# A change to a kernel

A Trainium2 kernel in Tile for eight cores. Each change is traced through the code before it is run; then its result is given, and at the end why.

## The inputs

From the reference program:

~~~python
kernel_name = 'mk_decoder_postln_d1_seqx_r4_360cb6'
~~~

The reference program's inputs, by name, type and shape, before any split over the cores:

~~~text
x: bfloat16 [16, 256, 512]
ctx_2048: bfloat16 [16, 256, 512]
mask_Bx1x2048_fk1: bfloat16 [16, 1, 512]
L0_attn_W_in_states: bfloat16 [1024, 512]
L0_attn_W_in_gates: bfloat16 [1024, 512]
L0_attn_conv_w: bfloat16 [1024, 4]
L0_attn_conv_b: bfloat16 [1024]
L0_attn_W_dt: bfloat16 [128, 1024]
L0_attn_W_b: bfloat16 [16, 1024]
L0_attn_W_c: bfloat16 [16, 1024]
L0_attn_W_dtproj: bfloat16 [1024, 128]
L0_attn_b_dtproj: bfloat16 [1024]
L0_attn_A_log: bfloat16 [1024, 16]
L0_attn_D: bfloat16 [1024]
L0_attn_W_out: bfloat16 [512, 1024]
L0_xattn_Wq: bfloat16 [256, 256]
L0_xattn_bq: bfloat16 [256]
L0_xattn_Wk: bfloat16 [256, 256]
L0_xattn_bk: bfloat16 [256]
L0_xattn_Wv: bfloat16 [256, 256]
L0_xattn_bv: bfloat16 [256]
L0_ffn_w_gate_up: bfloat16 [4096, 512]
L0_ffn_w_down: bfloat16 [512, 2048]
~~~

## The kernel

This version passes the check below.

~~~python
import contextlib
import numpy as np
import concourse.bass as bass
import concourse.tile as tile
from concourse import mybir
AF = mybir.ActivationFunctionType
ALU = mybir.AluOpType
AX = mybir.AxisListType
BF = mybir.dt.bfloat16
F16 = mybir.dt.float16
F32 = mybir.dt.float32
F32R = mybir.dt.float32r
GROUP = [list(range(8))]
ALL = ("core_a", "core_b", "hbm")
def input_shard_spec():
    return {
        "x": (ALL, None, None),
        "ctx_2048": (ALL, None, None),
        "mask_Bx1x2048_fk1": (ALL, None, None),
        "L0_attn_W_in_gates": (ALL, None),
        "L0_attn_W_out": (None, ALL),
        "L0_ffn_w_gate_up": (ALL, None),
        "L0_ffn_w_down": (None, ALL),
    }
def kernel(tc, ins, outs):
    nc = tc.nc
    V, S, G, T = nc.vector, nc.scalar, nc.gpsimd, nc.tensor
    out = outs[0]
    es = contextlib.ExitStack()
    with es:
        cst = es.enter_context(tc.sbuf_pool(name="cst", bufs=1))
        act = es.enter_context(tc.sbuf_pool(name="act", bufs=1))
        wrk = es.enter_context(tc.sbuf_pool(name="wrk", bufs=2))
        base = es
        psB = base.enter_context(tc.psum_pool(name="psB", bufs=2))
        psY = base.enter_context(tc.psum_pool(name="psY", bufs=1))
        late = contextlib.ExitStack()
        psG = late.enter_context(tc.psum_pool(name="psG", bufs=5))
        def gen():
            return psG.tile([128, 512], F32, name="g", tag="g")
        def genb():
            return psG.tile([128, 1024], BF, name="gb", tag="g")
        def behind(ins, prev):
            tc.add_manual_dep(ins.ins, prev.ins.name, mybir.DependencyInfo(mybir.DependencyClass.NoSync, mybir.DependencyReason.DATA),
                              reason="order")
        rows = cst.tile([64, 128], BF, name="rows")
        V.memset(rows[:], 0.0)
        zero = wrk.tile([128, 512], BF, name="zero", tag="u")
        V.memset(zero[:], 0.0)
        xt = [act.tile([128, 2, 512], BF, name=f"x{b}", tag=f"x{b}") for b in range(2)]
        nc.sync.dma_start(out=xt[0][:], in_=ins["x"][0].rearrange("(j p) f -> p j f", p=128))
        winn = act.tile([128, 8, 512], BF, name="winn", tag="dB1")
        for h in range(2):
            nc.scalar.dma_start(
                out=winn[:, 4 * h:4 * h + 4, :],
                in_=ins["L0_attn_W_in_states"][512 * h:512 * h + 512, :].rearrange("(j p) f -> p j f", p=128))
        convw = cst.tile([128, 8, 4], BF, name="convw")
        nc.sync.dma_start(out=convw[:], in_=ins["L0_attn_conv_w"].rearrange("(j p) k -> p j k", p=128))
        def rowload(r0, n, ap):
            nc.sync.dma_start(out=rows[r0:r0 + n, :], in_=ap)
        rowload(0, 8, ins["L0_attn_conv_b"].rearrange("(r c) -> r c", c=128))
        rowload(8, 8, ins["L0_attn_b_dtproj"].rearrange("(r c) -> r c", c=128))
        rowload(16, 8, ins["L0_attn_D"].rearrange("(r c) -> r c", c=128))
        rowload(24, 2, ins["L0_xattn_bq"].rearrange("(r c) -> r c", c=128))
        rowload(26, 2, ins["L0_xattn_bk"].rearrange("(r c) -> r c", c=128))
        rowload(32, 8, ins["mask_Bx1x2048_fk1"].rearrange("b o (r c) -> (b o r) c", c=128))
        wdtn = act.tile([128, 1024], BF, name="wdtn", tag="wdtn")
        nc.sync.dma_start(out=wdtn[:], in_=ins["L0_attn_W_dt"][:, :])
        wbcn = act.tile([32, 1024], BF, name="wbcn", tag="wbcn")
        nc.sync.dma_start(out=wbcn[0:16, :], in_=ins["L0_attn_W_b"][:, :])
        nc.sync.dma_start(out=wbcn[16:32, :], in_=ins["L0_attn_W_c"][:, :])
        wdpn = act.tile([128, 8, 128], BF, name="wdpn", tag="wdpn")
        nc.sync.dma_start(out=wdpn[:], in_=ins["L0_attn_W_dtproj"].rearrange("(j p) r -> p j r", p=128))
        alog = cst.tile([128, 8, 16], BF, name="alog")
        nc.sync.dma_start(out=alog[:], in_=ins["L0_attn_A_log"].rearrange("(j p) n -> p j n", p=128))
        gatn = act.tile([128, 512], BF, name="gatn", tag="gatn")
        nc.gpsimd.dma_start(out=gatn[:], in_=ins["L0_attn_W_in_gates"][:, :])
        outn = act.tile([128, 4, 128], BF, name="outn")
        nc.gpsimd.dma_start(out=outn[:], in_=ins["L0_attn_W_out"].rearrange("(j p) d -> p j d", p=128))
        gupn = act.tile([128, 4, 512], BF, name="gupn", tag="dt1")
        nc.gpsimd.dma_start(out=gupn[:], in_=ins["L0_ffn_w_gate_up"].rearrange("(j p) c -> p j c", p=128))
        dwnn = act.tile([128, 4, 256], BF, name="dwnn", tag="uT1")
        nc.gpsimd.dma_start(out=dwnn[:], in_=ins["L0_ffn_w_down"].rearrange("(j p) f -> p j f", p=128))
        qkvn = act.tile([128, 3, 2, 256], BF, name="qkvn", tag="z")
        for i, nm in enumerate(("Wq", "Wk", "Wv")):
            nc.gpsimd.dma_start(out=qkvn[:, i], in_=ins["L0_xattn_" + nm].rearrange("(j p) c -> p j c", p=128))
        bvr = cst.tile([1, 256], BF, name="bvr")
        nc.gpsimd.dma_start(out=bvr[:], in_=ins["L0_xattn_bv"].rearrange("(o c) -> o c", o=1))
        ctxt = [act.tile([128, 2, 512], BF, name=f"ctx{b}", tag=f"ctx{b}") for b in range(2)]
        for b in range(2):
            nc.sync.dma_start(out=ctxt[b][:], in_=ins["ctx_2048"][b].rearrange("(j p) f -> p j f", p=128))
        nc.sync.dma_start(out=xt[1][:], in_=ins["x"][1].rearrange("(j p) f -> p j f", p=128))
        ident = cst.tile([128, 128], BF, name="ident")
        G.memset(ident[:], 0.0)
        G.affine_select(out=ident[:], in_=ident[:], compare_op=ALU.not_equal, fill=1.0, base=0, pattern=[[-1, 128]], channel_multiplier=1)
        identh = cst.tile([128, 128], F16, name="identh")
        V.tensor_copy(identh[:], ident[:])
        mhalf = cst.tile([128, 1], F32, name="mhalf")
        V.memset(mhalf[:], -0.5)
        oneb = cst.tile([1, 128], BF, name="oneb")
        V.memset(oneb[:], 1.0)
        par = cst.tile([128, 2], F32, name="par")
        V.tensor_reduce(par[:, 0:1], ident[:].rearrange("p (a two s) -> p two a s", two=2, s=16)[:, 0], AX.XY, ALU.add)
        V.tensor_reduce(par[:, 1:2], ident[:].rearrange("p (a two s) -> p two a s", two=2, s=16)[:, 1], AX.XY, ALU.add)
        warm = gen()
        for _ in range(8):
            T.matmul(warm[:], zero[:, 0:128], zero[:], start=True, stop=True)
        spare = cst.tile([1, 2], F32, name="spare")
        S.activation(spare[:, 0:1], zero[0:1, 0:1], AF.Silu)
        eng = [0]
        def evict(o, i):
            eng[0] += 1
            if eng[0] % 2:
                V.tensor_copy(o, i)
            else:
                S.copy(o, i)
        def xT_of(b, ev):
            xT = wrk.tile([128, 4, 256], BF, name="xT", tag="xT")
            p = genb()
            for k in range(4):
                for j in range(2):
                    T.transpose(p[:, k * 256 + j * 128:k * 256 + j * 128 + 128], xt[b][:, j, k * 128:(k + 1) * 128], ident[:])
            ev(xT[:].rearrange("p k l -> p (k l)"), p[:])
            return xT
        xT0 = xT_of(0, evict)
        winT = act.tile([128, 4, 8, 128], BF, name="winT", tag="winT")
        cwf = cst.tile([128, 8, 4], F32, name="cwf")
        V.tensor_copy(cwf[:], convw[:])
        diagW = act.tile([128, 8, 4, 128], F32R, name="diagW", tag="diagW")
        for h in range(2):
            for k2 in range(2):
                p = genb()
                for kk in range(2):
                    for dt in range(4):
                        T.transpose(p[:, kk * 512 + dt * 128:kk * 512 + dt * 128 + 128],
                                    winn[:, 4 * h + dt, (2 * k2 + kk) * 128:(2 * k2 + kk + 1) * 128], ident[:])
                evict(winT[:, 2 * k2:2 * k2 + 2, 4 * h:4 * h + 4, :].rearrange("p k a b -> p k (a b)"), p[:].rearrange("p (k x) -> p k x", k=2))
        rpb = psG.tile([128, 64], BF, name="rpb", tag="g")
        T.transpose(rpb[:], rows[:], ident[:64, :64])
        cols = cst.tile([128, 64], F32, name="cols")
        V.tensor_copy(cols[:], rpb[:])
        for dt in range(8):
            for k in range(4):
                (V if dt < 5 else G).tensor_scalar(diagW[:, dt, k, :], ident[:], cwf[:, dt, k:k + 1], None, ALU.mult)
        wdtT = act.tile([128, 8, 128], F32R, name="wdtT", tag="wdtT")
        wbcT = cst.tile([128, 8, 32], F32R, name="wbcT")
        wdpT = act.tile([128, 8, 128], F32R, name="wdpT", tag="wdpT")
        negA = cst.tile([128, 8, 16], F32, name="negA")
        diagD = cst.tile([128, 8, 128], BF, name="diagD")
        bkm = cst.tile([128, 2, 2], F32, name="bkm")
        def small_weights():
            p = genb()
            for dt in range(8):
                T.transpose(p[:, dt * 128:dt * 128 + 128], wdtn[:, dt * 128:dt * 128 + 128], ident[:])
            evict(wdtT[:].rearrange("p a b -> p (a b)"), p[:])
            p = genb()
            for dt in range(8):
                T.transpose(p[:, dt * 32:dt * 32 + 32], wbcn[:, dt * 128:dt * 128 + 128], ident[:32, :32])
            evict(wbcT[:].rearrange("p a b -> p (a b)"), p[:, 0:256])
            p = genb()
            for dt in range(8):
                T.transpose(p[:, dt * 128:dt * 128 + 128], wdpn[:, dt, :], ident[:])
            evict(wdpT[:].rearrange("p a b -> p (a b)"), p[:])
        NA = 4
        abuf = [cst.tile([128, 2, 256], F32, name=f"abuf{i}") for i in range(NA)]
        for a in abuf:
            G.memset(a[:, :, 0:1], 0.0)
        acnt = [0]
        cbd = [nc.dram_tensor(f"c_rows{b}", [16, 256], BF) for b in range(2)]
        F, GS = {}, {}
        def front(b, xT, ev, between=None):
            hs = act.tile([128, 8, 256], BF, name=f"hs{b}", tag=f"hs{b}")
            hsf = act.tile([128, 8, 256], F32R, name=f"hsf{b}", tag="hf", bufs=2)
            hps = {}
            def proj(d2):
                hp = wrk.tile([128, 2, 259], F32R, name="hp", tag="hp", bufs=3)
                V.memset(hp[:, :, 0:3].bitcast(F32), 0.0)
                p = gen()
                for h in range(2):
                    for k in range(4):
                        T.matmul(p[:, h * 256:h * 256 + 256], winT[:, k, 2 * d2 + h, :], xT[:, k, :], start=k == 0, stop=k == 3)
                ev(hp[:, :, 3:259], p[:].rearrange("p (a l) -> p a l", a=2))
                hps[d2] = hp
            def conv(d2):
                hp = hps[d2]
                p = gen()
                for h in range(2):
                    for k in range(4):
                        T.matmul(p[:, h * 256:h * 256 + 256], diagW[:, 2 * d2 + h, k, :], hp[:, h, k:k + 256], start=k == 0, stop=k == 3)
                hps[d2] = p
            def silu(d2):
                p = hps[d2]
                for h in range(2):
                    dt = 2 * d2 + h
                    S.activation(hsf[:, dt, :], p[:, h * 256:h * 256 + 256], AF.Silu, bias=cols[:, dt:dt + 1])
            def contract(d2):
                for k in (2 * d2, 2 * d2 + 1):
                    T.matmul(pts[:, 0:256], wdtT[:, k, :], hsf[:, k, :], start=k == 0, stop=k == 7)
                    T.matmul(pbc[0:32, 0:256], wbcT[:, k, :], hsf[:, k, :], start=k == 0, stop=k == 7)
            def narrow(d2):
                G.tensor_copy(hs[:, 2 * d2:2 * d2 + 2, :], hsf[:, 2 * d2:2 * d2 + 2, :].bitcast(F32))
            proj(0)
            yield
            for d2 in range(4):
                if d2 < 3:
                    proj(d2 + 1)
                if d2 == 1 and between:
                    between()
                conv(d2)
                if b == 0:
                    silu(d2)
                    narrow(d2)
                    if d2 == 1:
                        pts, pbc = [psB.tile([128, 512], F32, name=nm, tag="dbu") for nm in ("pts", "pbc")]
                        contract(0)
                    if d2:
                        contract(d2)
                yield
            if b:
                for d2 in range(4):
                    silu(d2)
                for _ in gates(b, xT):
                    pass
                yield
                pts, pbc = gen(), gen()
                for d2 in range(4):
                    narrow(d2)
                    contract(d2)
                    yield
            p = pts
            tsb = wrk.tile([128, 256], F32R, name="tsb", tag="tsb", bufs=1)
            ev(tsb[:], p[:, 0:256])
            BC = wrk.tile([32, 256], BF, name="BC", tag="BC", bufs=1)
            ev(BC[:], pbc[0:32, 0:256])
            nc.sync.dma_start(out=cbd[b][:, :], in_=BC[16:32, :])
            Cb = act.tile([128, 16, 256], BF, name=f"Cb{b}", tag=f"Cb{b}")
            nc.sync.dma_start(out=Cb[:].rearrange("p n l -> p (n l)"),
                              in_=cbd[b][:, :].rearrange("n l -> (n l)").unsqueeze(0).to_broadcast([128, 4096]))
            pt = genb()
            for j in range(2):
                T.transpose(pt[:, j * 16:j * 16 + 16], BC[0:16, j * 128:j * 128 + 128], ident[0:16, 0:16])
            BT = wrk.tile([128, 2, 16], BF, name="BT", tag="BT", bufs=1)
            ev(BT[:].rearrange("p a b -> p (a b)"), pt[:, 0:32])
            yield
            dtf = act.tile([128, 8, 256], BF, name=f"dt{b}", tag=f"dt{b}")
            zp = []
            for d2 in range(4):
                p = gen()
                for h in range(2):
                    T.matmul(p[:, h * 256:h * 256 + 256], wdpT[:, 2 * d2 + h, :], tsb[:], start=True, stop=True)
                zp.append(p)
            for d2 in range(4):
                for h in range(2):
                    dt = 2 * d2 + h
                    sp = S.activation(dtf[:, dt, :], zp[d2][:, h * 256:h * 256 + 256], AF.Softplus, bias=cols[:, 8 + dt:9 + dt])
            if b == 0:
                behind(S.activation(negA[:], alog[:], AF.Exp), sp)
                V.tensor_scalar(negA[:], negA[:], -1.0, None, ALU.mult)
            yield
            dB = act.tile([128, 2, 16, 128], BF, name=f"dB{b}", tag=f"dB{b}")
            uT = act.tile([128, 2, 8, 128], BF, name=f"uT{b}", tag=f"uT{b}")
            for q in range(4):
                for j in range(2):
                    (G if b or q > 1 else V).tensor_tensor(dB[:, j, 4 * q:4 * q + 4], ident[:].unsqueeze(1).to_broadcast([128, 4, 128]),
                                    BT[:, j, 4 * q:4 * q + 4].unsqueeze(2).to_broadcast([128, 4, 128]), ALU.mult)
                u = wrk.tile([128, 2, 256], BF, name="u", tag="u")
                V.tensor_tensor(u[:], dtf[:, 2 * q:2 * q + 2, :], hs[:, 2 * q:2 * q + 2, :], ALU.mult)
                p = genb()
                for j in range(2):
                    for h in range(2):
                        T.transpose(p[:, j * 256 + h * 128:j * 256 + h * 128 + 128], u[:, h, j * 128:j * 128 + 128], ident[:])
                ev(uT[:, :, 2 * q:2 * q + 2, :].rearrange("p j a d -> p j (a d)"), p[:, 0:512].rearrange("p (j x) -> p j x", j=2))
                yield
            F[b] = [hs, dtf, dB, Cb, uT]
        def gates(b, xT):
            gs = act.tile([128, 8, 256], BF, name=f"gs{b}", tag=f"gs{b}")
            GS[b] = gs
            for d2 in range(4):
                p = gen()
                for h in range(2):
                    for k in range(4):
                        T.matmul(p[:, h * 256:h * 256 + 256], gatT[:, 2 * d2 + h, k, :], xT[:, k, :], start=k == 0, stop=k == 3)
                o = gs[:, 2 * d2:2 * d2 + 2, :].rearrange("p a l -> p (a l)")
                if b:
                    S.activation(o, p[:], AF.Silu)
                else:
                    th = wrk.tile([128, 512], BF, name="th", tag="u")
                    S.activation(th[:], p[:], AF.Tanh, scale=0.5)
                    V.scalar_tensor_tensor(o, th[:], 1.0, p[:], ALU.add, ALU.mult)
                yield
        gat_all = cst.tile([128, 8, 1024], BF, name="gat_all")
        gatT = gat_all[:, :, 0:512].rearrange("p r (k d) -> p r k d", k=4)
        outT = gat_all[:, :, 512:1024]
        ffn_d = nc.dram_tensor("ffn_gathered", [8, 128, 3072], BF)
        FW = {}
        def load_ffn_weights():
            gup, dwn = [], []
            for r, tag in enumerate(("dt0", "hs0", "uT0", "gs0")):
                t = act.tile([128, 4, 512], BF, name=f"gup{r}", tag=tag)
                nc.sync.dma_start(out=t[:].rearrange("p a b -> p (a b)"), in_=ffn_d[r, :, 0:2048])
                gup.append(t[:])
            for r, tag in ((4, "dB0"), (6, "Cb0")):
                t = act.tile([128, 2, 4, 512], BF, name=f"gup{r}", tag=tag)
                nc.sync.dma_start(out=t[:].rearrange("p r a b -> p r (a b)"), in_=ffn_d[r:r + 2, :, 0:2048].rearrange("r p f -> p r f"))
                gup += [t[:, 0], t[:, 1]]
            t = act.tile([128, 8, 2, 512], BF, name="dwn", tag="diagW")
            nc.sync.dma_start(out=t[:].rearrange("p r a b -> p r (a b)"), in_=ffn_d[:, :, 2048:3072].rearrange("r p f -> p r f"))
            FW["gup"], FW["dwn"] = gup, [t[:, i] for i in range(8)]
        def gather(dst, src, pattern="R p f -> S p R f"):
            with tc.collective(replica_groups=GROUP, shared_outs=[dst], sems=1) as cc:
                (recv,) = cc.sems
                cc.remote_dma_broadcast_einops(dst, src, remote_sem=recv, repeat=pattern)
                cc.wait_inc(recv, 16, acquire=[dst])
        def prep1():
            mine = act.tile([128, 1024], BF, name="mine1", tag="gs1")
            p = genb()
            for k in range(4):
                T.transpose(p[:, k * 128:k * 128 + 128], gatn[:, k * 128:k * 128 + 128], ident[:])
            for j in range(4):
                T.transpose(p[:, 512 + j * 128:640 + j * 128], outn[:, j, :], ident[:])
            evict(mine[:], p[:])
            gather(gat_all[:], mine[:])
        wsc = cst.tile([128, 2], F32, name="wsc")
        sums = cst.tile([128, 2], F32, name="sums")
        ssum = cst.tile([128, 8, 2], F32, name="ssum")
        wT = []
        def prep2a():
            junk = act.tile([128, 2048], BF, name="junk", tag="hs1")
            S.activation(junk[:], gupn[:].rearrange("p a b -> p (a b)"), AF.Abs, accum_out=sums[:, 0:1])
            S.activation(junk[:, 0:1024], dwnn[:].rearrange("p a b -> p (a b)"), AF.Abs, accum_out=sums[:, 1:2])
            gather(ssum[:], sums[:])
        def prep2b():
            w = act.tile([128, 3072], BF, name="wT", tag="Cb1")
            for k in range(2):
                p = genb()
                for kk in range(2):
                    for j in range(4):
                        T.transpose(p[:, kk * 512 + j * 128:kk * 512 + j * 128 + 128], gupn[:, j, (2 * k + kk) * 128:(2 * k + kk + 1) * 128], ident[:])
                evict(w[:, k * 1024:k * 1024 + 1024], p[:])
            p = genb()
            for i in range(2):
                for j in range(4):
                    T.transpose(p[:, i * 512 + j * 128:i * 512 + j * 128 + 128], dwnn[:, j, i * 128:i * 128 + 128], ident[:])
            evict(w[:, 2048:3072], p[:])
            s2 = cst.tile([128, 2], F32, name="s2")
            V.tensor_reduce(s2[:], ssum[:].rearrange("p r c -> p c r"), AX.X, ALU.add)
            p = gen()
            ones = act.tile([128, 128], F32, name="ones", tag="gatn")
            V.memset(ones[:], 1.0)
            T.matmul(p[:, 0:2], ones[:], s2[:], start=True, stop=True)
            V.tensor_scalar(wsc[:, 0:1], p[:, 0:1], 1.0 / (4096 * 512), 1e-5, ALU.mult, ALU.max)
            V.tensor_scalar(wsc[:, 1:2], p[:, 1:2], 1.0 / (2048 * 512), 1e-5, ALU.mult, ALU.max)
            lim = cst.tile([128, 6], F32, name="lim")
            V.tensor_scalar(lim[:, 0:2], wsc[:], -1.0, None, ALU.mult)
            V.reciprocal(lim[:, 2:4], lim[:, 0:2])
            t16 = act.tile([128, 3072], F16, name="t16w", tag="hf", bufs=2)
            mine = act.tile([128, 3072], BF, name="mine2", tag="hf", bufs=2)
            for (a, e, c) in ((0, 2048, 0), (2048, 3072, 1)):
                V.tensor_scalar(w[:, a:e], w[:, a:e], wsc[:, c:c + 1], lim[:, c:c + 1], ALU.min, ALU.max)
                V.tensor_scalar(t16[:, a:e], w[:, a:e], lim[:, 2 + c:3 + c], 1536.0, ALU.mult, ALU.add)
                V.tensor_scalar(mine[:, a:e], t16[:, a:e], 1536.0, None, ALU.subtract)
            gather(ffn_d[:, :, :], mine[:], "R p f -> S R p f")
        Z = {}
        def mamba(b):
            hs, dtf, dB, Cb, uT = F[b]
            z = act.tile([128, 8, 256], BF, name=f"z{b}", tag="z")
            Z[b] = z
            pend = []
            ytile, last = [None], [None]
            def reduce_n(dt, q, hc):
                first = None
                if q == 0:
                    ytile[0] = psY.tile([128, 512], F32, name="y", tag="y")[:, 0:256]
                    first = T.matmul(ytile[0], diagD[:, dt, :], hs[:, dt, :], start=True, stop=False)
                for i in range(4):
                    m = T.matmul(ytile[0], ident[:], hc[:, i, :], start=False, stop=(q == 3 and i == 3))
                    first = first or m
                behind(first, last[0])
            def gate(dt):
                V.scalar_tensor_tensor(z[:, dt, :], ytile[0], 1.0 if b else 0.5, GS[b][:, dt, :], ALU.mult, ALU.mult)
            for dt in range(8):
                for q in range(4):
                    h = wrk.tile([128, 4, 256], BF, name="h", tag="h", bufs=3)
                    for i in range(2):
                        a = abuf[acnt[0] % NA]
                        acnt[0] += 1
                        n = 4 * q + 2 * i
                        for e in range(2):
                            S.activation(a[:, e, 1:256], dtf[:, dt, 1:256], AF.Exp, scale=negA[:, dt, n + e:n + e + 1])
                        p = psB.tile([128, 512], F32, name="dbu", tag="dbu").rearrange("p (a l) -> p a l", a=2)
                        for j in (0, 0, 1, 1):
                            last[0] = T.matmul(p[:, :, j * 128:j * 128 + 128], uT[:, j, dt, :], dB[:, j, n:n + 2, :], start=True, stop=True)
                        V.tensor_tensor_scan(h[:, 2 * i:2 * i + 2, :].rearrange("p a l -> p (a l)"), a[:].rearrange("p a l -> p (a l)"),
                                             p[:].rearrange("p a l -> p (a l)"), 0.0, ALU.mult, ALU.add)
                        if i == 0 and len(pend) > 1:
                            reduce_n(*pend.pop(0))
                        if i == 1 and q == 1 and dt:
                            gate(dt - 1)
                            if b and dt == 7:
                                out_proj(b, range(7))
                        yield
                    hc = wrk.tile([128, 4, 256], BF, name="hc", tag="hc", bufs=3)
                    G.tensor_tensor(hc[:], h[:], Cb[:, 4 * q:4 * q + 4, :], ALU.mult)
                    pend.append((dt, q, hc))
            while pend:
                reduce_n(*pend.pop(0))
                yield
            gate(7)
        def ln_stats(src):
            st = wrk.tile([128, 6], F32, name="st", tag="st", bufs=2)
            mv = wrk.tile([128, 2], F32, name="mv", tag="mv", bufs=2)
            r = wrk.tile([128, 3], F32, name="rs", tag="rs", bufs=4)
            V.bn_stats(st[:], src)
            V.bn_aggr(mv[:], st[:])
            V.tensor_scalar(r[:, 0:1], mv[:, 1:2], 1e-5, None, ALU.add)
            G.tensor_tensor(r[:, 1:2], r[:, 0:1], mhalf[:], ALU.pow)
            V.scalar_tensor_tensor(r[:, 2:3], mv[:, 0:1], -1.0, r[:, 1:2], ALU.mult, ALU.mult)
            return r
        KV = {}
        bq4 = cst.tile([128, 1], F32, name="bq4")
        qkvT = cst.tile([128, 3, 2, 256], BF, name="qkvT")
        def prep_qkv():
            for i in range(3):
                p = genb()
                for k in range(2):
                    for j in range(2):
                        T.transpose(p[:, k * 256 + j * 128:k * 256 + j * 128 + 128], qkvn[:, i, j, k * 128:k * 128 + 128], ident[:])
                evict(qkvT[:, i].rearrange("p k o -> p (k o)"), p[:, 0:512])
            V.tensor_scalar(bq4[:], cols[:, 25:26], 0.25, None, ALU.mult)
            for ot in range(2):
                V.tensor_scalar(bkm[:, ot, :], par[:], cols[:, 26 + ot:27 + ot], None, ALU.mult)
        def kv(b):
            kz = act.tile([128, 2, 2, 512], BF, name=f"kz{b}")
            va = act.tile([128, 4, 16, 17], BF, name=f"va{b}")
            for ot in range(2):
                p = gen()
                for k in range(2):
                    T.matmul(p[:], qkvT[:, 1, k, ot * 128:ot * 128 + 128], ctxt[b][:, k, :], start=k == 0, stop=k == 1)
                V.tensor_scalar(kz[:, ot, 0, :], p[:], cols[:, 26 + ot:27 + ot], par[:, 0:1], ALU.add, ALU.mult)
                S.activation(kz[:, ot, 1, :], p[:], AF.Identity, bias=bkm[:, ot, 1:2], scale=par[:, 1:2])
                yield
            for st in range(4):
                p = gen()
                for k in range(2):
                    T.matmul(p[:, 0:256], ctxt[b][:, k, st * 128:st * 128 + 128], qkvT[:, 2, k, :], start=k == 0, stop=False)
                T.matmul(p[:, 0:256], oneb[:], bvr[:], start=False, stop=True)
                m = cols[:, 32 + b * 4 + st:33 + b * 4 + st]
                S.activation(va[:, st, :, 0:16], p[:, 0:256].rearrange("p (h d) -> p h d", h=16), AF.Copy, scale=m)
                V.tensor_copy(va[:, st, :, 16:17], m.unsqueeze(1).to_broadcast([128, 16, 1]))
                yield
            KV[b] = (kz, va)
        X2 = {}
        PS = {}
        def pair():
            return PS["s"].tile([128, 2, 512], F32, name="s2b", tag="s2b")
        def bank(shape=(128, 512), dt=F32):
            return psB.tile(list(shape), dt, name="bk", tag="dbu")
        PRE = {}
        def out_proj(b, dts):
            if b not in PRE:
                PRE[b] = pair()
                for j in range(2):
                    T.matmul(PRE[b][:, j, :], ident[:], xt[b][:, j, :], start=True, stop=False)
            for j in range(2):
                for dt in dts:
                    T.matmul(PRE[b][:, j, :], Z[b][:, dt, j * 128:j * 128 + 128], outT[:, dt, :], start=False, stop=dt == 7)
        def attn(b):
            z = Z[b]
            x1 = act.tile([128, 2, 512], BF, name="x1", tag="wdtn")
            out_proj(b, range(8) if b == 0 else [7])
            pp = PRE[b]
            for j in range(2):
                p = pp[:, j, :]
                r = ln_stats(p)
                S.activation(x1[:, j, :], p, AF.Identity, bias=r[:, 2:3], scale=r[:, 1:2])
                yield
            qt = act.tile([128, 2, 512], BF, name="qt", tag="wbcn")
            pp = pair()
            for ot in range(2):
                for k in range(2):
                    T.matmul(pp[:, ot, :], qkvT[:, 0, k, ot * 128:ot * 128 + 128], x1[:, k, :], start=k == 0, stop=k == 1)
            V.tensor_scalar(qt[:, 0, :], pp[:, 0, :], cols[:, 24:25], 0.25, ALU.add, ALU.mult)
            if b:
                S.activation(qt[:, 1, :], pp[:, 1, :], AF.Identity, bias=bq4[:], scale=0.25)
            else:
                V.tensor_scalar(qt[:, 1, :], pp[:, 1, :], cols[:, 25:26], 0.25, ALU.add, ALU.mult)
            yield
            kz, va = KV[b]
            at = act.tile([128, 4, 256], BF, name="at", tag="wdpn")
            sc = {}
            def scores(step):
                g, st = step // 4, step % 4
                ot, hp, pr = g // 4, (g // 2) % 2, g % 2
                p = pair()
                for e in range(2):
                    base = 32 * (2 * hp + e)
                    T.matmul(p[:, e, :], kz[base:base + 32, ot, pr, st * 128:st * 128 + 128], qt[base:base + 32, ot, :],
                             start=True, stop=True, tile_position=(base, 0))
                sc[step] = p
            po = [None]
            pts = {}
            def weigh(step):
                g, st = step // 4, step % 4
                ot, hp, pr = g // 4, (g // 2) % 2, g % 2
                if g % 2 == 0 and st == 0:
                    po[0] = PS["o"].tile([128, 512], F32, name="po", tag="po")
                pov = po[0][:, 0:272].rearrange("p (h t d) -> p h t d", h=4, t=4)
                pt = pts.pop(step)
                for e in range(2):
                    hd = ot * 8 + hp * 4 + pr + 2 * e
                    for tt in range(4):
                        T.matmul(pov[:, pr + 2 * e, tt, :], pt[:, e, tt * 128:tt * 128 + 128], va[:, st, hd, :],
                                 start=st == 0 and pr == 0 and e == 0 and tt == 0, stop=st == 3, skip_group_check=True)
                if pr == 1 and st == 3:
                    rc = wrk.tile([128, 4, 4, 1], F32, name="rc", tag="rc")
                    V.tensor_scalar(rc[:], pov[:, :, :, 16:17], 1e-30, None, ALU.max)
                    V.reciprocal(rc[:], rc[:])
                    tm = cols[:, 32 + b * 4:36 + b * 4].unsqueeze(1).unsqueeze(3).to_broadcast([128, 4, 4, 1])
                    V.tensor_tensor(rc[:], rc[:], tm, ALU.mult)
                    hg = ot * 2 + hp
                    V.tensor_tensor(at[:, :, hg * 64:hg * 64 + 64].rearrange("p t (h d) -> p h t d", h=4), pov[:, :, :, 0:16],
                                    rc[:].to_broadcast([128, 4, 4, 16]), ALU.mult)
            scores(0)
            yield
            for step in range(32):
                p = sc.pop(step)
                pt = pts[step] = wrk.tile([128, 2, 512], BF, name="pt", tag="hp", bufs=3)
                S.activation(pt[:].rearrange("p e t -> p (e t)"), p[:].rearrange("p e t -> p (e t)"), AF.Exp)
                if step + 1 < 32:
                    scores(step + 1)
                if step:
                    weigh(step - 1)
                yield
            weigh(31)
            yield
            x2f = act.tile([128, 2, 512], F32, name="x2f", tag="wdtT" if b == 0 else "uT1")
            pp = pair()
            for ot in range(2):
                p = pp[:, ot, :]
                T.matmul(p, ident[:], x1[:, ot, :], start=True, stop=False)
                for tt in range(4):
                    T.matmul(p[:, tt * 128:tt * 128 + 128], at[:, tt, ot * 128:ot * 128 + 128], ident[:], start=False, stop=tt == 3)
            for ot in range(2):
                p = pp[:, ot, :]
                r = ln_stats(p)
                S.activation(x2f[:, ot, :], p, AF.Identity, bias=r[:, 2:3], scale=r[:, 1:2])
                yield
            X2[b] = x2f
        def quant_scale(mx, w):
            qs = wrk.tile([128, 5], F32, name="qs", tag="qs", bufs=4)
            V.tensor_scalar(qs[:, 0:1], mx, 1e-5, 1.0 / 127.0, ALU.max, ALU.mult)
            V.reciprocal(qs[:, 1:2], qs[:, 0:1])
            V.scalar_tensor_tensor(qs[:, 4:5], qs[:, 0:1], -1.0, wsc[:, w:w + 1], ALU.mult, ALU.mult)
            if w == 0:
                V.tensor_scalar(qs[:, 2:3], qs[:, 4:5], 0.5, None, ALU.mult)
                V.tensor_tensor(qs[:, 3:4], qs[:, 2:3], qs[:, 4:5], ALU.mult)
            return qs
        mine_o = [None, None]
        def ffn(b):
            x2f = X2[b]
            mine_o[b] = act.tile([128, 2, 512], BF, name=f"mo{b}", tag=f"x{b}")
            st = [{}, {}]
            def quant_x(j):
                d = st[j]
                mx = wrk.tile([128, 1], F32, name="mx", tag="mx")
                V.tensor_reduce(mx[:], x2f[:, j, :], AX.X, ALU.max, apply_absolute_value=True)
                qs = d["qs"] = quant_scale(mx[:], 0)
                t16 = wrk.tile([128, 512], F16, name="t16", tag="u")
                V.tensor_scalar(t16[:], x2f[:, j, :], qs[:, 1:2], 1536.0, ALU.mult, ALU.add)
                d["t16"] = t16
            def turn_x(j):
                d = st[j]
                pT = bank((128, 1024), F16)
                for k in range(4):
                    T.transpose(pT[:, k * 128:k * 128 + 128], d["t16"][:, k * 128:k * 128 + 128], identh[:])
                d["xqT"] = wrk.tile([128, 4, 128], BF, name="xqT", tag="xqT")
                V.tensor_scalar(d["xqT"][:].rearrange("p a b -> p (a b)"), pT[:, 0:512], 1536.0, None, ALU.subtract)
                d["hf"] = act.tile([128, 2048], F32, name="hf", tag="hf", bufs=2)
                d["mx4"] = wrk.tile([128, 5], F32, name="mx4", tag="mx4")
            def up(j, fb):
                d = st[j]
                qs, hf = d["qs"], d["hf"]
                if PS["mode"] == "s":
                    p = pair()
                    pp = [p[:, 0, :], p[:, 1, :]]
                else:
                    pp = [bank()[:], bank()[:]]
                for e in range(2):
                    for k in range(4):
                        T.matmul(pp[e], d["xqT"][:, k, :], FW["gup"][fb + 4 * e][:, k, :], start=k == 0, stop=k == 3)
                ts_ = act.tile([128, 2, 512], F32, name="ts_", tag="wdpT")
                th, sa = ts_[:, 0, :], ts_[:, 1, :]
                ho = hf[:, fb * 512:fb * 512 + 512]
                if b:
                    S.activation(sa, pp[0], AF.Silu, scale=qs[:, 4:5])
                    V.scalar_tensor_tensor(ho, pp[1], qs[:, 4:5], sa, ALU.mult, ALU.mult)
                else:
                    S.activation(th, pp[0], AF.Tanh, scale=qs[:, 2:3])
                    V.scalar_tensor_tensor(sa, th, 1.0, pp[0], ALU.add, ALU.mult)
                    V.scalar_tensor_tensor(ho, pp[1], qs[:, 3:4], sa, ALU.mult, ALU.mult)
                V.tensor_reduce(d["mx4"][:, fb:fb + 1], hf[:, fb * 512:fb * 512 + 512], AX.X, ALU.max, apply_absolute_value=True)
            def quant_h(j):
                d = st[j]
                V.tensor_reduce(d["mx4"][:, 4:5], d["mx4"][:, 0:4], AX.X, ALU.max)
                q2 = d["q2"] = quant_scale(d["mx4"][:, 4:5], 1)
                d["hw"] = hw = act.tile([128, 2, 1024], F16, name="hw", tag="winT")
                S.activation(hw[:, 0, :], d["hf"][:, 0:1024], AF.Copy, scale=q2[:, 1:2], bias=1536.0)
                V.tensor_scalar(hw[:, 1, :], d["hf"][:, 1024:2048], q2[:, 1:2], 1536.0, ALU.mult, ALU.add)
            def turn_h(j):
                d = st[j]
                d["hqT"] = []
                for g in range(2):
                    pT = bank((128, 1024), F16)
                    for i in range(8):
                        T.transpose(pT[:, i * 128:i * 128 + 128], d["hw"][:, g, i * 128:i * 128 + 128], identh[:])
                    hqT = wrk.tile([128, 8, 128], BF, name="hqT", tag="xT")
                    d["hqT"].append(hqT)
                    o = hqT[:].rearrange("p a b -> p (a b)")
                    if g:
                        V.tensor_scalar(o, pT[:], 1536.0, None, ALU.subtract)
                    else:
                        S.activation(o, pT[:], AF.Copy, bias=-1536.0)
            def down(j):
                d = st[j]
                p = psY.tile([128, 512], F32, name="pd", tag="y") if PS["mode"] == "b" else PS["o"].tile([128, 512], F32, name="pd", tag="po")
                for f in range(16):
                    T.matmul(p[:], d["hqT"][f // 8][:, f % 8, :], FW["dwn"][f // 2][:, f % 2, :], start=f == 0, stop=f == 15)
                d["p"] = p
            def norm(j):
                d = st[j]
                x3 = wrk.tile([128, 512], F32, name="x3", tag="x3", bufs=1)
                V.scalar_tensor_tensor(x3[:], d["p"][:], d["q2"][:, 4:5], x2f[:, j, :], ALU.mult, ALU.add)
                r = ln_stats(x3[:])
                S.activation(mine_o[b][:, j, :], x3[:], AF.Identity, bias=r[:, 2:3], scale=r[:, 1:2])
            quant_x(0)
            yield
            quant_x(1)
            turn_x(0)
            yield
            turn_x(1)
            yield
            for fb in range(4):
                up(0, fb)
                yield
            quant_h(0)
            up(1, 0)
            yield
            up(1, 1)
            yield
            turn_h(0)
            yield
            up(1, 2)
            yield
            up(1, 3)
            yield
            down(0)
            quant_h(1)
            yield
            norm(0)
            yield
            turn_h(1)
            yield
            down(1)
            yield
            norm(1)
            yield
        def store(b, j):
            ev = act.tile([128, 8, 512], BF, name="ev", tag=("dB1", "Cb1")[j])
            gather(ev[:], mine_o[b][:, j, :])
            dst = out.rearrange("(r b) (j p) f -> b j p r f", b=2, p=128)[b, j]
            nc.sync.dma_start(out=dst, in_=ev[:])
        def drain(g):
            for _ in g:
                pass
        def merge(main, other, ratio, finish=True):
            credit = 0.0
            for _ in main:
                credit += ratio
                while credit >= 1:
                    next(other, None)
                    credit -= 1
            if finish:
                drain(other)
        def scalar_copy(o, i):
            S.copy(o, i)
        def early():
            small_weights()
            for dt in range(8):
                V.tensor_scalar(diagD[:, dt, :], ident[:], cols[:, 16 + dt:17 + dt], None, ALU.mult)
            prep1()
            prep2a()
        drain(front(0, xT0, evict, early))
        def others0():
            yield from gates(0, xT0)
            prep2b()
            prep_qkv()
            yield
            yield from kv(0)
            xT1 = xT_of(1, scalar_copy)
            yield from front(1, xT1, scalar_copy)
            yield from kv(1)
        merge(mamba(0), others0(), 0.6)
        late.close()
        PS["s"] = es.enter_context(tc.psum_pool(name="psS", bufs=2, reuse_waits="tile"))
        PS["o"] = es.enter_context(tc.psum_pool(name="psO", bufs=1, reuse_waits="tile"))
        PS["mode"] = "s"
        def others1():
            load_ffn_weights()
            yield from attn(0)
            yield from ffn(0)
        rest = others1()
        merge(mamba(1), rest, 0.7, False)
        PS["mode"] = "b"
        merge(attn(1), rest, 0.4)
        store(0, 0)
        store(0, 1)
        PS["mode"] = "s"
        drain(ffn(1))
        store(1, 0)
        store(1, 1)
~~~

## The check

Each version is built for the chip and then run in the instruction-level simulator with its race detector on. The run must end, and the outputs must be finite and agree with the reference within bounds. A version can fail by a data race, a semaphore race, a deadlock, NaN or inf, wrong values, a read of memory that it has not written, or a refusal by the build. The simulator fills memory that was never written with NaN and refuses most reads of bytes that still belong to an earlier tile. Tile gives a tile its slot at its first write; tiles of one tag take their slots in the order in which the code first writes them, while other ready work may be reordered; a deadlock over slots is found when the kernel is built.

## Change 1, to the kernel above

~~~diff
--- before.py
+++ after.py
@@ -40,9 +40,15 @@
             return psG.tile([128, 512], F32, name="g", tag="g")
         def genb():
             return psG.tile([128, 1024], BF, name="gb", tag="g")
+        def after(ins, prev):
+            tc.add_manual_dep(ins.ins, prev.ins.name, mybir.DependencyInfo(mybir.DependencyClass.Sync, mybir.DependencyReason.DATA),
+                              reason="group")
         def behind(ins, prev):
             tc.add_manual_dep(ins.ins, prev.ins.name, mybir.DependencyInfo(mybir.DependencyClass.NoSync, mybir.DependencyReason.DATA),
                               reason="order")
+        ident = cst.tile([128, 128], BF, name="ident")
+        G.memset(ident[:], 0.0)
+        G.affine_select(out=ident[:], in_=ident[:], compare_op=ALU.not_equal, fill=1.0, base=0, pattern=[[-1, 128]], channel_multiplier=1)
         rows = cst.tile([64, 128], BF, name="rows")
         V.memset(rows[:], 0.0)
         zero = wrk.tile([128, 512], BF, name="zero", tag="u")
@@ -90,9 +96,6 @@
         for b in range(2):
             nc.sync.dma_start(out=ctxt[b][:], in_=ins["ctx_2048"][b].rearrange("(j p) f -> p j f", p=128))
         nc.sync.dma_start(out=xt[1][:], in_=ins["x"][1].rearrange("(j p) f -> p j f", p=128))
-        ident = cst.tile([128, 128], BF, name="ident")
-        G.memset(ident[:], 0.0)
-        G.affine_select(out=ident[:], in_=ident[:], compare_op=ALU.not_equal, fill=1.0, base=0, pattern=[[-1, 128]], channel_multiplier=1)
         identh = cst.tile([128, 128], F16, name="identh")
         V.tensor_copy(identh[:], ident[:])
         mhalf = cst.tile([128, 1], F32, name="mhalf")
@@ -171,7 +174,7 @@
         def front(b, xT, ev, between=None):
             hs = act.tile([128, 8, 256], BF, name=f"hs{b}", tag=f"hs{b}")
             hsf = act.tile([128, 8, 256], F32R, name=f"hsf{b}", tag="hf", bufs=2)
-            hps = {}
+            hps, tail = {}, [None]
             def proj(d2):
                 hp = wrk.tile([128, 2, 259], F32R, name="hp", tag="hp", bufs=3)
                 V.memset(hp[:, :, 0:3].bitcast(F32), 0.0)
@@ -186,13 +189,15 @@
                 p = gen()
                 for h in range(2):
                     for k in range(4):
-                        T.matmul(p[:, h * 256:h * 256 + 256], diagW[:, 2 * d2 + h, k, :], hp[:, h, k:k + 256], start=k == 0, stop=k == 3)
+                        tail[0] = T.matmul(p[:, h * 256:h * 256 + 256], diagW[:, 2 * d2 + h, k, :], hp[:, h, k:k + 256], start=k == 0, stop=k == 3)
                 hps[d2] = p
             def silu(d2):
                 p = hps[d2]
                 for h in range(2):
                     dt = 2 * d2 + h
-                    S.activation(hsf[:, dt, :], p[:, h * 256:h * 256 + 256], AF.Silu, bias=cols[:, dt:dt + 1])
+                    i = S.activation(hsf[:, dt, :], p[:, h * 256:h * 256 + 256], AF.Silu, bias=cols[:, dt:dt + 1])
+                    if b and dt == 0:
+                        after(i, tail[0])
             def contract(d2):
                 for k in (2 * d2, 2 * d2 + 1):
                     T.matmul(pts[:, 0:256], wdtT[:, k, :], hsf[:, k, :], start=k == 0, stop=k == 7)
@@ -217,10 +222,9 @@
                         contract(d2)
                 yield
             if b:
-                for d2 in range(4):
-                    silu(d2)
-                for _ in gates(b, xT):
-                    pass
+                with tc.high_priority():
+                    for d2 in range(4):
+                        silu(d2)
                 yield
                 pts, pbc = gen(), gen()
                 for d2 in range(4):
@@ -247,12 +251,13 @@
             for d2 in range(4):
                 p = gen()
                 for h in range(2):
-                    T.matmul(p[:, h * 256:h * 256 + 256], wdpT[:, 2 * d2 + h, :], tsb[:], start=True, stop=True)
+                    m = T.matmul(p[:, h * 256:h * 256 + 256], wdpT[:, 2 * d2 + h, :], tsb[:], start=True, stop=True)
                 zp.append(p)
-            for d2 in range(4):
-                for h in range(2):
-                    dt = 2 * d2 + h
-                    sp = S.activation(dtf[:, dt, :], zp[d2][:, h * 256:h * 256 + 256], AF.Softplus, bias=cols[:, 8 + dt:9 + dt])
+            with tc.high_priority():
+                for dt in range(8):
+                    sp = S.activation(dtf[:, dt, :], zp[dt // 2][:, dt % 2 * 256:dt % 2 * 256 + 256], AF.Softplus, bias=cols[:, 8 + dt:9 + dt])
+                    if b and dt == 0:
+                        after(sp, m)
             if b == 0:
                 behind(S.activation(negA[:], alog[:], AF.Exp), sp)
                 V.tensor_scalar(negA[:], negA[:], -1.0, None, ALU.mult)
@@ -261,7 +266,7 @@
             uT = act.tile([128, 2, 8, 128], BF, name=f"uT{b}", tag=f"uT{b}")
             for q in range(4):
                 for j in range(2):
-                    (G if b or q > 1 else V).tensor_tensor(dB[:, j, 4 * q:4 * q + 4], ident[:].unsqueeze(1).to_broadcast([128, 4, 128]),
+                    (G if (j if b else q > 1) else V).tensor_tensor(dB[:, j, 4 * q:4 * q + 4], ident[:].unsqueeze(1).to_broadcast([128, 4, 128]),
                                     BT[:, j, 4 * q:4 * q + 4].unsqueeze(2).to_broadcast([128, 4, 128]), ALU.mult)
                 u = wrk.tile([128, 2, 256], BF, name="u", tag="u")
                 V.tensor_tensor(u[:], dtf[:, 2 * q:2 * q + 2, :], hs[:, 2 * q:2 * q + 2, :], ALU.mult)
@@ -272,7 +277,7 @@
                 ev(uT[:, :, 2 * q:2 * q + 2, :].rearrange("p j a d -> p j (a d)"), p[:, 0:512].rearrange("p (j x) -> p j x", j=2))
                 yield
             F[b] = [hs, dtf, dB, Cb, uT]
-        def gates(b, xT):
+        def gates(b, xT, gen):
             gs = act.tile([128, 8, 256], BF, name=f"gs{b}", tag=f"gs{b}")
             GS[b] = gs
             for d2 in range(4):
@@ -281,12 +286,9 @@
                     for k in range(4):
                         T.matmul(p[:, h * 256:h * 256 + 256], gatT[:, 2 * d2 + h, k, :], xT[:, k, :], start=k == 0, stop=k == 3)
                 o = gs[:, 2 * d2:2 * d2 + 2, :].rearrange("p a l -> p (a l)")
-                if b:
-                    S.activation(o, p[:], AF.Silu)
-                else:
-                    th = wrk.tile([128, 512], BF, name="th", tag="u")
-                    S.activation(th[:], p[:], AF.Tanh, scale=0.5)
-                    V.scalar_tensor_tensor(o, th[:], 1.0, p[:], ALU.add, ALU.mult)
+                th = wrk.tile([128, 512], BF, name="th", tag="u")
+                S.activation(th[:], p[:], AF.Tanh, scale=0.5)
+                V.scalar_tensor_tensor(o, th[:], 1.0, p[:], ALU.add, ALU.mult)
                 yield
         gat_all = cst.tile([128, 8, 1024], BF, name="gat_all")
         gatT = gat_all[:, :, 0:512].rearrange("p r (k d) -> p r k d", k=4)
@@ -377,7 +379,7 @@
                     first = first or m
                 behind(first, last[0])
             def gate(dt):
-                V.scalar_tensor_tensor(z[:, dt, :], ytile[0], 1.0 if b else 0.5, GS[b][:, dt, :], ALU.mult, ALU.mult)
+                V.scalar_tensor_tensor(z[:, dt, :], ytile[0], 0.5, GS[b][:, dt, :], ALU.mult, ALU.mult)
             for dt in range(8):
                 for q in range(4):
                     h = wrk.tile([128, 4, 256], BF, name="h", tag="h", bufs=3)
@@ -416,6 +418,21 @@
             G.tensor_tensor(r[:, 1:2], r[:, 0:1], mhalf[:], ALU.pow)
             V.scalar_tensor_tensor(r[:, 2:3], mv[:, 0:1], -1.0, r[:, 1:2], ALU.mult, ALU.mult)
             return r
+        def ln_pair(p, o, split):
+            st = wrk.tile([128, 2, 6], F32, name="st2", tag="st2", bufs=1)
+            mv = wrk.tile([128, 2, 2], F32, name="mv2", tag="mv2", bufs=1)
+            r = wrk.tile([128, 3, 2], F32, name="rs2", tag="rs2", bufs=1)
+            for j in range(2):
+                V.bn_stats(st[:, j, :], p[:, j, :])
+                V.bn_aggr(mv[:, j, :], st[:, j, :])
+            V.tensor_scalar(r[:, 0, :], mv[:, :, 1], 1e-5, None, ALU.add)
+            G.tensor_tensor(r[:, 1, :], r[:, 0, :], mhalf[:].to_broadcast([128, 2]), ALU.pow)
+            V.scalar_tensor_tensor(r[:, 2, :], mv[:, :, 0], -1.0, r[:, 1, :], ALU.mult, ALU.mult)
+            S.activation(o[:, 0, :], p[:, 0, :], AF.Identity, bias=r[:, 2, 0:1], scale=r[:, 1, 0:1])
+            if split:
+                V.tensor_scalar(o[:, 1, :], p[:, 1, :], r[:, 1, 1:2], r[:, 2, 1:2], ALU.mult, ALU.add)
+            else:
+                S.activation(o[:, 1, :], p[:, 1, :], AF.Identity, bias=r[:, 2, 1:2], scale=r[:, 1, 1:2])
         KV = {}
         bq4 = cst.tile([128, 1], F32, name="bq4")
         qkvT = cst.tile([128, 3, 2, 256], BF, name="qkvT")
@@ -429,7 +446,7 @@
             V.tensor_scalar(bq4[:], cols[:, 25:26], 0.25, None, ALU.mult)
             for ot in range(2):
                 V.tensor_scalar(bkm[:, ot, :], par[:], cols[:, 26 + ot:27 + ot], None, ALU.mult)
-        def kv(b):
+        def kv(b, gen):
             kz = act.tile([128, 2, 2, 512], BF, name=f"kz{b}")
             va = act.tile([128, 4, 16, 17], BF, name=f"va{b}")
             for ot in range(2):
@@ -453,6 +470,8 @@
         PS = {}
         def pair():
             return PS["s"].tile([128, 2, 512], F32, name="s2b", tag="s2b")
+        def half():
+            return pair()[:, 0, :]
         def bank(shape=(128, 512), dt=F32):
             return psB.tile(list(shape), dt, name="bk", tag="dbu")
         PRE = {}
@@ -469,11 +488,8 @@
             x1 = act.tile([128, 2, 512], BF, name="x1", tag="wdtn")
             out_proj(b, range(8) if b == 0 else [7])
             pp = PRE[b]
-            for j in range(2):
-                p = pp[:, j, :]
-                r = ln_stats(p)
-                S.activation(x1[:, j, :], p, AF.Identity, bias=r[:, 2:3], scale=r[:, 1:2])
-                yield
+            ln_pair(pp, x1, b)
+            yield
             qt = act.tile([128, 2, 512], BF, name="qt", tag="wbcn")
             pp = pair()
             for ot in range(2):
@@ -539,12 +555,15 @@
                 p = pp[:, ot, :]
                 T.matmul(p, ident[:], x1[:, ot, :], start=True, stop=False)
                 for tt in range(4):
-                    T.matmul(p[:, tt * 128:tt * 128 + 128], at[:, tt, ot * 128:ot * 128 + 128], ident[:], start=False, stop=tt == 3)
-            for ot in range(2):
-                p = pp[:, ot, :]
-                r = ln_stats(p)
-                S.activation(x2f[:, ot, :], p, AF.Identity, bias=r[:, 2:3], scale=r[:, 1:2])
-                yield
+                    m = T.matmul(p[:, tt * 128:tt * 128 + 128], at[:, tt, ot * 128:ot * 128 + 128], ident[:], start=False, stop=tt == 3)
+            ln_pair(pp, x2f, b)
+            if b:
+                w = bank()
+                for i in range(12):
+                    k = T.matmul(w[:], ident[:], x1[:, 0, :], start=True, stop=True)
+                    if i == 0:
+                        behind(k, m)
+            yield
             X2[b] = x2f
         def quant_scale(mx, w):
             qs = wrk.tile([128, 5], F32, name="qs", tag="qs", bufs=4)
@@ -664,17 +683,23 @@
             yield
             norm(1)
             yield
-        def store(b, j):
-            ev = act.tile([128, 8, 512], BF, name="ev", tag=("dB1", "Cb1")[j])
-            gather(ev[:], mine_o[b][:, j, :])
-            dst = out.rearrange("(r b) (j p) f -> b j p r f", b=2, p=128)[b, j]
-            nc.sync.dma_start(out=dst, in_=ev[:])
+        def store(b, j, n=1):
+            f = 512 // n
+            ev = act.tile([128, n, 8, f], BF, name="ev", tag=("dB1", "Cb1")[j])
+            dst = out.rearrange("(r b) (j p) (n f) -> b j n p r f", b=2, p=128, n=n)[b, j]
+            for i in range(n):
+                gather(ev[:, i], mine_o[b][:, j, i * f:i * f + f])
+            for i in range(n):
+                nc.sync.dma_start(out=dst[i], in_=ev[:, i])
         def drain(g):
             for _ in g:
                 pass
-        def merge(main, other, ratio, finish=True):
+        def merge(main, other, ratio, finish=True, urgent=False):
             credit = 0.0
-            for _ in main:
+            while True:
+                with tc.high_priority() if urgent else contextlib.nullcontext():
+                    if next(main, 0) == 0:
+                        break
                 credit += ratio
                 while credit >= 1:
                     next(other, None)
@@ -690,15 +715,16 @@
             prep1()
             prep2a()
         drain(front(0, xT0, evict, early))
+        XT = []
         def others0():
-            yield from gates(0, xT0)
+            yield from gates(0, xT0, gen)
             prep2b()
             prep_qkv()
             yield
-            yield from kv(0)
+            yield from kv(0, gen)
             xT1 = xT_of(1, scalar_copy)
             yield from front(1, xT1, scalar_copy)
-            yield from kv(1)
+            XT.append(xT1)
         merge(mamba(0), others0(), 0.6)
         late.close()
         PS["s"] = es.enter_context(tc.psum_pool(name="psS", bufs=2, reuse_waits="tile"))
@@ -706,15 +732,17 @@
         PS["mode"] = "s"
         def others1():
             load_ffn_weights()
+            yield from gates(1, XT[0], half)
+            yield from kv(1, half)
             yield from attn(0)
             yield from ffn(0)
         rest = others1()
         merge(mamba(1), rest, 0.7, False)
         PS["mode"] = "b"
-        merge(attn(1), rest, 0.4)
+        merge(attn(1), rest, 0.4, urgent=True)
         store(0, 0)
         store(0, 1)
         PS["mode"] = "s"
         drain(ffn(1))
         store(1, 0)
-        store(1, 1)
+        store(1, 1, 2)
~~~

### Trace

1. The hunks, in order.
 - `after` adds a Sync edge helper. `ident` moves to the top of the `cst` pool.
 - `front`: `tail` holds the last conv matmul. For b=1 the first Silu and the first Softplus get `after` edges, and both activation groups go under `tc.high_priority()`. The inner `gates(b, xT)` call is removed. For b=1, `dB` is split between V and G by `j`.
 - `gates` and `kv` take an allocator argument `gen`. Gates use the Tanh form for both batches, and `gate` multiplies by 0.5 for both.
 - `ln_pair` (tags `st2`, `mv2`, `rs2`) replaces two `ln_stats` rounds in `attn`, which removes one yield at x1 and one at x2f. For b=1, twelve filler matmuls go into a `dbu` bank.
 - `half()` is the first bank of an `s2b` pair.
 - `store` gains `n`. `merge` gains `urgent` and a `next` loop.
 - `gates(1)` and `kv(1)` move from `others0` to the head of `others1`, using `half`. `XT` carries xT1.

2. `ident`: `G.memset` and `affine_select` now come before every reader, still on one tile. Tile orders the two by their shared tile. Closed.

3. `merge`: does `next(main, 0) == 0` misread a yield? The generators yield None, and `None == 0` is false. Exhaustion returns 0 and breaks. The count of credited yields is unchanged.

4. Gates arithmetic: `th` = tanh(p/2) and (th+1)·p = 2·silu(p), so the 0.5 in `gate` is right for b=1 as well. `p[:]` on the AP from `half()` is [128, 512], which is what `gates` and `kv` index. Each half sits in one 2 KiB bank, within the limit that the Trainium skill's PSUM page sets for one matmul output. `GS[1]` is set at the first `next(rest)`. `mamba(1)` reaches `gate(0)` on its 12th trip (dt=1, q=1, i=1), after about seven nexts, so the name exists and all four gate blocks have been traced. Closed.

5. `ln_pair` operands: `mv[:, :, 1]` is [128,2] and matches `r[:, 0, :]`. The pow on G has only SBUF operands. `V.tensor_scalar(o[:, 1, :], p[:, 1, :], ...)` has one PSUM tensor input and two F32 [P,1] scalars. These are legal. The new tiles add under 100 bytes per partition before padding.

6. `store(1, 1, 2)`: `ev` is [128,2,8,256], the same bytes as before. `ev[:, i]` is [128,8,256] and `dst[i]` is p r f = [128,8,256]. Shapes agree.

7. Tag `z` (bufs=1): z1's first write is `gate(0)` of `mamba(1)` on main trip 12. z0's last read is `out_proj(0)`, which now follows 4 gate and 6 kv yields, so it runs in the 11th next. z1's write is therefore traced before z0's last reads. Is that a cycle? `out_proj(0)` needs an `s2b` pair behind the ten `half()` pairs. Those need xT1, gatT, ctx1, qkvT and `th` slots, none of which wait on z1. `mamba(1)` may stall on `psY` until z0 is released, but the other chain is free to run. This costs time and closes with no cycle.

8. The same question has to be put to every single-slot tag shared by attn(0) and attn(1), because the ten added yields shift `rest`. Main yields of `mamba(1)`: 8·4·2 = 64 in the loops. `pend` goes 0→1 at the first (dt,q), 1→2 at the second, then pops one and pushes one each time, ending with 2. The closing `while pend` gives 2 more yields, so 66 in all. At ratio 0.7 the credit is 46.2, hence 46 calls of `next(rest)`.

9. Yields of `rest`, one per call:
 - 1 to 4: gates(1).
 - 5 to 10: kv(1), two `ot` and four `st`.
 - 11: `ln_pair(pp, x1, b)` of attn(0).
 - 12: qt.
 - 13: `scores(0)`.
 - 14 to 45: steps 0 to 31.
 - 46: `weigh(31)`.
 - 47: the x2f block.

 So `merge(mamba(1), rest, 0.7, False)` ends right after `weigh(31)`. The x2f block of attn(0), with `T.matmul(p, ident[:], x1[:, ot, :], start=True, stop=False)`, has not been traced. Before the change attn(0) had 2+1+1+32+1+2 = 39 yields, so 46 nexts covered it.

10. Next, `merge(attn(1), rest, 0.4, urgent=True)`. Credit restarts at 0.
 - Trip 1: `x1 = act.tile(..., tag="wdtn")` for b=1, `out_proj(1, [7])`, and `ln_pair` writes x1(1). Credit 0.4.
 - Trip 2: `pp = pair()` for qt, with matmuls reading `x1[:, k, :]` of x1(1). Credit 0.8.
 - Trip 3: `scores(0)` takes another pair. Credit 1.2, so `next(rest)` runs call 47: `pp = pair()` for x2f(0), reading x1(0).

 Thus the x2f(0) pair comes after the qt(1) and scores(1) pairs in the code order of tag `s2b`.

11. Does the scheduler escape by reordering, as it can in step 7?
 - x1(0) and x1(1) share tag `wdtn` in `act`, which has bufs=1. x1(1) gets its slot at its first write, which needs x1(0) released by all its readers, including the x2f(0) identity matmuls.
 - Those matmuls make the first write of the x2f(0) pair in tag `s2b`. Tiles of one tag are first written in code order, so that write follows the qt(1) pair's first write.
 - The qt(1) pair's first write is a matmul reading x1(1), which has not been written.

 The ring is x1(1) → x1(0) release → x2f(0) pair → qt(1) pair → x1(1). Every edge is a data or slot edge, so reordering cannot break it. Also PRE[1], taken at dt=7, holds one of the two `s2b` slots until `ln_pair` of attn(1) has read it. `high_priority` changes preference, not these edges.

12. Could the count be off by one? One more next would put x2f(0) before attn(1) and leave no ring. 66·0.7 = 46.2 is far from 47, so float error does not decide it. `kv` has two `yield`s in its first loop and four in its second, and `gates` has four. The count stands.

13. Remaining places. The `after` edges join matmuls to activations that follow them in the code, with no backward edge. `w = bank()` is written and never read, which leaves an ordinary release. `negA` still follows the last Softplus through `behind`. The `dB` split gives V and G disjoint `j` halves. The semantics of `tc.high_priority` are not printed, but nothing above depends on them.

14. Weighing: gates, LN, store and the z order close. The `wdtn`/`s2b` ring follows from fixed trace counts and holds on every schedule. It is met while the kernel is built, before any value is computed. The forecast is a slot deadlock at build.

Verdict before the run: it deadlocks (chance of passing: 6 in 100).

### Result

The version deadlocked.

~~~text
concourse.bass_interp.DeadlockException: Deadlock detected!
Tile x1_3036 (needed by I-3049, InstActivation from kernel.py::431) is waiting for a slot of tag 'wdtn' of pool 'act' (bufs=1); all of that tag's slots are held by x1_1957.
If the tiles on a line above must be live at the same time, raise bufs= for their tag or give some of them another tag.
Core 0, ins I-3050, InstTensorScalarPtr from kernel.py::433 deadlocked waiting for instruction I-3049, InstActivation from kernel.py::431 to complete in instruction I-3050
Core 0, ins I-3053, InstMatmult from kernel.py::497 deadlocked waiting for instruction I-3049, InstActivation from kernel.py::431 to complete in instruction I-3053
Core 0, ins I-3054, InstMatmult from kernel.py::497 deadlocked waiting for instruction I-3050, InstTensorScalarPtr from kernel.py::433 to complete in instruction I-3054
Core 0, ins I-3054, InstMatmult from kernel.py::497 deadlocked waiting for instruction I-3053, InstMatmult from kernel.py::497 to start in instruction I-3054
Core 0, ins I-3055, InstMatmult from kernel.py::497 deadlocked waiting for instruction I-3049, InstActivation from kernel.py::431 to complete in instruction I-3055
Core 0, ins I-3055, InstMatmult from kernel.py::497 deadlocked waiting for instruction I-3054, InstMatmult from kernel.py::497 to start in instruction I-3055
Core 0, ins I-3056, InstMatmult from kernel.py::497 deadlocked waiting for instruction I-3050, InstTensorScalarPtr from kernel.py::433 to complete in instruction I-3056
Core 0, ins I-3057, InstTensorScalarPtr from kernel.py::498 deadlocked waiting f
~~~

## Trying a fix

Steps 8 to 11 found this ring. The message's x1_3036 is x1(1), waiting for slot `wdtn`, held by x1_1957, which is x1(0). Rate 0.7 omits call 47. Rate 0.83 gives 54 calls: attn(0) whole, then seven ffn(0) calls, as before the change.

~~~diff
--- before.py
+++ after.py
@@ -738,5 +738,5 @@
             yield from ffn(0)
         rest = others1()
-        merge(mamba(1), rest, 0.7, False)
+        merge(mamba(1), rest, 0.83, False)
         PS["mode"] = "b"
         merge(attn(1), rest, 0.4, urgent=True)
~~~

66 trips at 0.83 make 54.78 credits. Call 47 falls on trip 57, before PRE[1] on trip 60 and before attn(1), so the x2f(0) pair precedes both and x1(0) can be released. The seven ffn(0) calls again use `s2b` beside PRE[1], with one slot rotating. The late z0 reads stay as in step 7. The split last store and the race detector remain untested, a moderate risk. Chance of passing: 82 in 100.

The patched version passed the check.

The run confirms that tracing x2f(0) before attn(1) removes the ring; the patched version was not run on a chip. The patch cures the fault for the check and keeps every hunk except the rate. It gives up interleaving calls 47 to 54 with attn(1). A separate `x1` tag per batch would also break this ring, but it needs 2 KiB more per partition, and the pools already take about 207.7 KiB of the about 208 KiB in SBUF, so it does not fit as a new tag. The split last store passed, but no run tested it alone. One detail of the forecast was too broad: of the seven ffn(0) calls, only the last four, which run `up`, take an `s2b` pair; the first three use `turn_x` and `quant_x`, which do not.

## Why change 1 failed

The deciding rule is the check's statement of Tile: a tile gets its slot at its first write, and first writes of one tag follow code order. A last reader of x1(0) traced after attn(1) has begun can therefore wait on attn(1) itself. Before the change, attn(0) stood near the head of `rest` with 39 yields, so the calls made during `mamba(1)` covered it. The closing `s2b` edge follows from that first-write order; the printed message, which is cut short, does not name it.

On a chip. The build stops while the instructions are being ordered, so no program exists and nothing reaches a chip.

The trace in hindsight. Steps 8 to 11 decided it, and they hold. The closing edge in step 11 rests on the stated first-write order, since the message does not show it. Step 12's case of exactly one more call was not run.

The patched version bears on step 7: at 0.83, z1's first write is still traced on trip 12, after nine calls (11 × 0.83 = 9.13) and before `out_proj(0)` in call 11, and that version passes. It also bears out steps 2 to 6 and 13 as far as the check can see, since it keeps those edits, though none of them was tested alone.

To carry over. When yields are added ahead of a generator that is interleaved by a credit ratio, recount how many calls the earlier merge makes. Where a reader of a single-slot tile is then traced after the next batch's first write of that tag, check that the reader does not itself wait on that write, be it through data or through the first-write order of another tag. The late reads of z0 in step 7 do not and pass; the late reads of x1(0) do, through `s2b`.
